# A change to a kernel

A Trainium2 kernel in raw Bass. Each change is traced through the code before it is run; then its result is given, and at the end why.

## The inputs

From the reference program:

~~~python
kernel_name = 'mk_xattn_seq_d2_seqx_r2_f949a3'
~~~

The reference program's inputs, by name, type and shape:

~~~text
x: float32 [8, 100, 640]
ctx_2048: float32 [8, 722, 1024]
fside_S_0: float32 [100]
L0_xattn_Wq: float32 [640, 640]
L0_xattn_Wk: float32 [640, 1024]
L0_xattn_Wv: float32 [640, 1024]
L0_xattn_Wk_ip: float32 [640, 1024]
L0_xattn_Wv_ip: float32 [640, 1024]
L0_xattn_Wo: float32 [640, 640]
L0_xattn_bo: float32 [640]
L1_xattn_Wq: float32 [640, 640]
L1_xattn_Wk: float32 [1024, 640]
L1_xattn_Wv: float32 [1024, 640]
L1_xattn_Wk_ip: float32 [1024, 640]
L1_xattn_Wv_ip: float32 [1024, 640]
L1_xattn_Wout: float32 [640, 640]
L1_xattn_bout: float32 [640]
~~~

## The kernel

This version passes the check below. Parts that the changes do not touch are left out, as marked.

~~~python
from contextlib import ExitStack
import concourse.bass as bass
import numpy as np
from concourse import mybir
ALU = mybir.AluOpType
ACT = mybir.ActivationFunctionType
AX = mybir.AxisListType
F32 = mybir.dt.float32
F32R = mybir.dt.float32r
F16 = mybir.dt.float16
BF16 = mybir.dt.bfloat16
I32 = mybir.dt.int32
RMAX = bass.bass_isa.ReduceOp.max
P = 128
B, S, C, CC = 8, 100, 640, 1024
TOK = 722
H, D = 20, 32
TEXT = 77
IP = TOK - TEXT
LAYERS = 2
HG = P // D
G = H // HG
KT = CC // P
CT = C // P
KEY = 108
NIP = -(-IP // KEY)
NT = 1 + NIP
TP = TEXT + 1
IPP = KEY * NIP
HALF = IPP // 2
LAST = IP - KEY * (NIP - 1)
TOKP = TP + IPP
Q4 = HG * S
VS = 3 * D + 2
PW = Q4 + 32
MT = B * S // 2
STEPS = B * G
EARLY = 2
SC = float(D) ** -0.5
SEM = 0.5
TINY = 1e-30
TOP = 2.0 ** 14
EXP_BITS = 0x7F800000
LOWEST = -3.0e38
def xattn_pair_kernel(nc, ctx_d, x_d, w_d, wq_d, wo_d, bias_d, mask_d, const_d, x1_d, out_d):
    with ExitStack() as stack:
        def sb(name, shape, dt):
            return stack.enter_context(nc.sbuf_tensor(name, shape, dt))
        def psum(name, shape, dt=F32):
            return stack.enter_context(nc.psum_tensor(name, shape, dt))
        def sem(name):
            return stack.enter_context(nc.semaphore(name))
        w_hi = sb("w_hi", [P, 4, KT, C], F16)
        w_lo = sb("w_lo", [P, 4, KT, C], F16)
        c_hi = sb("c_hi", [P, KT, TOKP], F16)
        c_lo = sb("c_lo", [P, KT, TOKP], F16)
        raw = sb("raw", [P, KT * TOKP], F32)
        ctx_raw = raw[:, :].rearrange("p (k t) -> p k t", k=KT)
        xh = raw[:, 0:CT * MT].rearrange("p (c t) -> p c t", c=CT)
        wq = raw[:, CT * MT:CT * MT + CT * C].rearrange("p (k n) -> p k n", k=CT)
        qo = sb("qo", [P, CT, B * S], F32)
        work = sb("work", [P, 2744 + TOKP + 512 + 3 * Q4], F32)
        w_raw = work[:, 0:KT * C]
        vst = work[:, 0:2744].bitcast(BF16).rearrange("p (b t h v) -> p b t h v", b=2, t=NT, h=HG)
        vT = work[:, 2744:2744 + TOKP]
        v_rest = work[:, 2744 + TOKP:2744 + TOKP + 512]
        prob = work[:, 2744 + TOKP + 512:2744 + TOKP + 512 + 3 * Q4].rearrange("p (r q) -> p r q", r=3)
        pwork = sb("pwork", [P, CT * C], F32)
        wo = pwork[:, :].rearrange("p (k n) -> p k n", k=CT)
        sel_raw = pwork[:, 0:2 * KEY]
        p_hi = pwork[:, 0:NT * PW // 2].bitcast(F16).rearrange("p (t q) -> p t q", t=NT)
        p_lo = pwork[:, NT * PW // 2:NT * PW].bitcast(F16).rearrange("p (t q) -> p t q", t=NT)
        k_hi = sb("k_hi", [P, 2, IPP], F32R)
        k_lo = sb("k_lo", [P, 2, IPP], F32R)
        kt32 = sb("kt32", [P, G, TP], F32)
        kt_hi = sb("kt_hi", [P, G, TP], F32R)
        kt_lo = sb("kt_lo", [P, G, TP], F32R)
        q_row = sb("q_row", [P, CT, S], F32)
        qbd = sb("qbd", [P, HG, S], F32)
        q_hi = sb("q_hi", [P, HG, S], F32R)
        q_lo = sb("q_lo", [P, HG, S], F32R)
# ... lines 82 to 88 left out
        bias = sb("bias", [P, LAYERS, CT], F32)
        mask = sb("mask", [S, LAYERS], F32)
        mx = sb("mx", [S, P], F32)
        semq = sb("semq", [S, 2, HALF], F32)
        semk = sb("semk", [KEY, NIP, S], F32)
        ti = sb("ti", [P, 2, HALF], F32)
        pT = sb("pT", [TEXT, S], F32)
        acc = sb("acc", [S, 2, HG, D], F32)
        den = sb("den", [S, 2, HG], F32)
        wscale = sb("wscale", [P, 4], F32)
        winv = sb("winv", [P, 4], F32)
        cs = sb("cs", [P, 8], F32)
        cparts = sb("cparts", [P, KT], F32)
        ws = sb("ws", [P, 4], F32)
# ... lines 103 to 107 left out
        rows = psum("rows", [P, 2, 512])
        st = psum("st", [P, 2, 512])
        pv = psum("pv", [P, 2, 512])
        banks = (bankA, bankB)
        const_in, sel_ok = sem("const_in"), sem("sel_ok")
        w_in, w_chain, w_high, w_low = sem("w_in"), sem("w_chain"), sem("w_high"), sem("w_low")
        ctx_parts = sem("ctx_parts")
        ctx_in, ctx_chain, ctx_high, ctx_low = sem("ctx_in"), sem("ctx_chain"), sem("ctx_high"), sem("ctx_low")
        wq_in, wo_in, xh_in = sem("wq_in"), sem("wo_in"), sem("xh_in")
        x1_out, y_out = sem("x1_out"), sem("y_out")
        lin_full, q_evac, out_evac = sem("lin_full"), sem("q_evac"), sem("out_evac")
        row_full, row_free = sem("row_full"), sem("row_free")
# ... lines 120 to 123 left out
        qrow_ok, qbd_ok, q_high, q_low = sem("qrow_ok"), sem("qbd_ok"), sem("q_high"), sem("q_low")
        s_full, sadd, p_high, p_low = sem("s_full"), sem("sadd"), sem("p_high"), sem("p_low")
        pv_full, pv_read, norm, o_sum = sem("pv_full"), sem("pv_read"), sem("norm"), sem("o_sum")
        probs, pads, inv_ok = sem("probs"), sem("pads"), sem("inv_ok")
        PRIMED = (s_full, pv_full, p_high, p_low, row_free, vt_full, v_res, v_parts, q_low, pv_read, qrow_ok)
        def after(eng, s, n):
            eng.wait_ge(s, n + 1 if s in PRIMED else n)
        def row_uses(l, last):
            names = [(n, 0) for n in ("logit", "ti", "pT", "semq", "semk")] if l else []
            for g in range(G):
                names += [(n, g) for n in ("max0", "max1", "max2", "max3", "shift")]
                if g:
                    names.append(("oT", g - 1))
                if g == G - 3 and not (l and last):
                    names.append(("cmax", g))
            return names + ([] if last else [("kt", 0)]) + [("oT", G - 1)]
        USES = [1 + (B - 1) * len(row_uses(l, False)) + len(row_uses(l, True)) for l in range(LAYERS)]
        def is_last(i):
            return isinstance(i, int) and i == B - 1
        def row_use(l, i, name, g=0):
            if name == "kt" and isinstance(i, int):
                return sum(USES[:l])
            return i * len(row_uses(l, False)) + (sum(USES[:l]) + 1 + row_uses(l, is_last(i)).index((name, g)))
        def step(l, i, g):
            return i * G + (l * STEPS + g)
        block = stack.enter_context(nc.Block())
        @block.sync
        def _(sp):
            sp.dma_start(const[:], const_d[:, 0:P + 3 * HG]).then_inc(const_in, 16)
            sp.dma_start(sel_raw, const_d[:, P + 3 * HG:]).then_inc(const_in, 16)
            sp.dma_start(bias[:], bias_d).then_inc(const_in, 16)
            sp.dma_start(mask[:], mask_d).then_inc(const_in, 16)
            sp.dma_start(raw[:], ctx_d[0]).then_inc(ctx_in, 16)
            def linear_half(l, half, first):
                sp.dma_start(xh, (x1_d if l == LAYERS else x_d)[half]).then_inc(xh_in, 16)
            for l in range(LAYERS):
                sp.wait_ge(ctx_low, KT * (l * B + 1))
                sp.dma_start(wq, wq_d[l]).then_inc(wq_in, 16)
                for half in range(2):
                    if half:
                        sp.wait_ge(q_evac, CT * (2 * l + 1))
                        if l:
                            sp.wait_ge(x1_out, 16)
                    sp.dma_start(xh, x_d[half]).then_inc(xh_in, 16)
                    if l == 1:
                        if half == 0:
                            after(sp, pv_full, STEPS)
                            sp.dma_start(wo, wo_d[0]).then_inc(wo_in, 16)
                        sp.wait_ge(out_evac, CT * (half + 1))
                        sp.dma_start(x1_d[half], xh).then_inc(x1_out, 16)
                sp.wait_ge(q_evac, CT * 2 * (l + 1))
                if l:
                    sp.wait_ge(x1_out, 32)
                with sp.Fori(0, B - l) as i:
                    sp.wait_ge(ctx_low, i * KT + KT * (l * B + 1))
                    sp.dma_start(raw[:], ctx_d[bass.ds(i + 1, 1)].rearrange("o p n -> (o p) n")).then_inc(ctx_in, 16)
            sp.wait_ge(ctx_low, KT * LAYERS * B)
            sp.dma_start(xh, x1_d[0]).then_inc(xh_in, 16)
            after(sp, pv_full, LAYERS * STEPS)
            sp.dma_start(wo, wo_d[1]).then_inc(wo_in, 16)
            for half in range(2):
                if half:
                    sp.wait_ge(y_out, 16)
                    sp.dma_start(xh, x1_d[1]).then_inc(xh_in, 16)
                sp.wait_ge(out_evac, CT * (half + 3))
                sp.dma_start(out_d[half], xh).then_inc(y_out, 16)
            sp.wait_ge(y_out, 32)
        @block.tensor
        def _(pe):
            lin = [0]
            def linear(weight, src, half, evac_of):
                for c in range(CT):
                    n = lin[0]
                    if c >= 2:
                        pe.wait_ge(evac_of, CT * half + c - 1)
                    for k in range(CT):
                        mm = nc.tensor.matmul(banks[n % 2][:, 0:MT], weight[:, k, c * P:(c + 1) * P], src(k),
                                              start=(k == 0), stop=(k == CT - 1))
                    mm.then_inc(lin_full, 1)
                    lin[0] += 1
            def out_phase(l):
                for half in range(2):
                    pe.wait_ge(wo_in, 16 * (l + 1))
                    pe.wait_ge(q_evac, CT * (2 * (l + 1) + (half if l == 0 else 0)))
                    if half and l == 1:
                        pe.wait_ge(out_evac, CT * 3)
                    linear(wo, lambda k: qo[:, k, half * MT:(half + 1) * MT], 2 * l + half, out_evac)
                    if l == 0:
                        q_half(1, half)
            def q_half(l, half):
                pe.wait_ge(wq_in, 16 * (l + 1))
                if l:
                    pe.wait_ge(out_evac, CT * (half + 1))
                else:
                    pe.wait_ge(xh_in, 16 * (half + 1))
                    if half:
                        pe.wait_ge(q_evac, CT)
                linear(wq, lambda k: xh[:, k, :], 2 * l + half, q_evac)
            def pairs(out, hi_lo_w, hi_lo_x, ks=range(KT), each_k=None):
                for k in ks:
                    if each_k:
# ... lines 225 to 229 left out
            def weights(w, g):
                return [lambda k, t=t: t[:, w, k, g * P:(g + 1) * P] for t in (w_hi, w_lo)]
            def tokens(a, b):
                return [lambda k, t=t: t[:, k, a:b] for t in (c_hi, c_lo)]
            def k_text(l, i):
                after(pe, row_free, row_use(l, i, "kt"))
                for g in range(G):
                    mm = pairs(rows[:, 0, g * TP:(g + 1) * TP], weights(0, g), tokens(0, TP))
                mm.then_inc(row_full, 1)
# ... lines 239 to 328 left out
            def o_turn(l, i, g):
                pe.wait_ge(o_sum, step(l, i, g) + 1)
                after(pe, row_free, row_use(l, i, "oT", g))
                nc.tensor.transpose(rows[:, 0, 0:S], acc[:, 0].rearrange("s h d -> s (h d)"),
                                    ident[0:S, 0:S]).then_inc(row_full, 1)
            def project(l, i, g):
                return {
                    "K0": lambda: k_unit(l, i, g, 0), "K1": lambda: k_unit(l, i, g, 1),
                    "K1a": lambda: k_unit(l, i, g, 1, range(0, KT // 2)),
                    "K1b": lambda: k_unit(l, i, g, 1, range(KT // 2, KT)),
                    "V0a": lambda: v_unit(l, i, g, 0, 0), "V0b": lambda: v_unit(l, i, g, 0, 1),
                    "V1a": lambda: v_unit(l, i, g, 1, 0), "V1b": lambda: v_unit(l, i, g, 1, 1),
                    "T0": lambda: v_turn(l, i, g, 0), "T1": lambda: v_turn(l, i, g, 1),
                    "PVa": lambda: weigh(l, i, g - 2, 0), "PVb": lambda: weigh(l, i, g - 2, 1),
                }
# ... lines 344 to 360 left out
                after(pe, row_free, row_use(l, i, "semq"))
# ... lines 362 to 365 left out
                after(pe, row_free, row_use(l, i, "semk"))
# ... lines 367 to 371 left out
            FIRST = {0: ("K0", "K1", "V0a", "V0b", "V1a", "V1b", "T0", "T1"),
                     1: ("V0b", "V1a", "V1b", "", "", "", "T0", "T1")}
            MIDDLE = ("K0", "PVa PVb", "K1", "V0a", "V0b", "V1a V1b", "T0", "T1")
            LAST_STEP = ("", "", "PVa", "", "PVb", "", "", "")
            def row(l, i):
                for g in range(G):
                    unit = project(l, i, g + 1)
                    places = [names.split() for names in
                              (FIRST[l] if g == 0 else LAST_STEP if g == G - 1 else MIDDLE)]
                    def fill(place):
                        for name in places[place]:
                            unit[name]()
                    if g == G - 1 and not is_last(i):
                        places[6], places[7] = ["K0"], ["K1"]
                    if l and g == 0:
                        semantic(l, i, unit)
                    for h in range(HG):
                        fill(h)
                        max_scores(l, i, g, h)
                    fill(4)
                    max_turn(l, i, g)
                    score_tile(l, i, g, 0), score_tile(l, i, g, 1)
                    add_shift(l, i, g, 0), add_shift(l, i, g, 1)
                    if 0 < g < G - 1:
                        o_turn(l, i, g - 1)
                    for j in range(2, NT):
                        if j == 4 and g == G - 3 and not (l and is_last(i)):
                            context_turn(l, i)
                        if j % 2 == 0:
                            fill(5 + (j - 2) // 2)
                        score_tile(l, i, g, j)
                        add_shift(l, i, g, j)
                o_turn(l, i, G - 2)
                if is_last(i):
                    weigh(l, i, G - 1, 0), weigh(l, i, G - 1, 1)
                    o_turn(l, i, G - 1)
                else:
                    k_text(l, i)
                    weigh(l, i, G - 1, 0), weigh(l, i, G - 1, 1)
                    for name in ("V0a", "V0b", "V1a", "T0", "V1b"):
                        unit[name]()
                    o_turn(l, i, G - 1)
                    unit["T1"]()
            pe.wait_ge(const_in, 64)
            for half in range(2):
                q_half(0, half)
            for l in range(LAYERS):
                pe.wait_ge(w_low, 8 * (l + 1))
                pe.wait_ge(q_evac, 2 * CT * (l + 1))
                pe.wait_ge(sel_ok, 2)
                pe.wait_ge(pads, l + 1)
                first = project(l, -1, G)
                first["K0"](), first["K1"]()
                k_text(l, -1)
                for name in ("V0a", "V0b", "V1a", "T0", "V1b", "T1"):
                    first[name]()
                with pe.Fori(0, B - 1) as i:
                    row(l, i)
                row(l, B - 1)
                after(pe, row_free, row_use(l, B - 1, "oT", G - 1) + 1)
                out_phase(l)
        @block.scalar
        def _(act):
            def load_weight(l, w):
                if w or l:
                    act.wait_ge(w_low, 2 * (4 * l + w))
                if l and w == 0:
                    after(act, pv_full, l * STEPS)
                act.dma_start(w_raw, w_d[l * 4 + w]).then_inc(w_in, 16)
            def split_weight(l, w):
                act.wait_ge(w_chain, 6 * (4 * l + w) + 6)
                for n in range(2):
                    a, b = n * KT // 2, (n + 1) * KT // 2
                    nc.scalar.activation(w_hi[:, w, a:b, :].rearrange("p k c -> p (k c)"), w_raw[:, a * C:b * C],
                                         ACT.Copy, scale=wscale[:, w:w + 1]).then_inc(w_high, 1)
            def split_context(k):
                nc.scalar.activation(c_hi[:, k, :], ctx_raw[:, k, :], ACT.Copy, scale=cs[:, 4:5]).then_inc(ctx_high, 1)
            def q_half(l, half):
                for c in range(CT):
                    n = (CT * half + c) if l == 0 else 2 * CT + 2 * CT * half + CT + c
                    act.wait_ge(lin_full, n + 1)
                    nc.scalar.activation(qo[:, c, half * MT:(half + 1) * MT], banks[n % 2][:, 0:MT],
                                         ACT.Copy).then_inc(q_evac, 1)
            def k_text(l, i):
                act.wait_ge(row_full, row_use(l, i, "kt") + 1)
                after(act, s_full, i * G * NT + (l * STEPS + G) * NT)
                nc.scalar.activation(kt32[:].rearrange("p g t -> p (g t)"), rows[:, 0, 0:G * TP], ACT.Copy,
                                     scale=inv[:, 0:1]).then_inc(row_free, 1)
                after(act, row_free, row_use(l, i, "kt") + 1)
                nc.scalar.activation(kt_hi[:], kt32[:], ACT.Copy).then_inc(kt_high, 1)
            def k_unit(l, i, g, c):
                u = step(l, i, g)
                act.wait_ge(k_full, 2 * u + (c + 1))
                if g == G and c == 0:
                    act.wait_ge(inv_ok, i + (l * B + 2))
# ... lines 467 to 506 left out
            def o_turn(l, i, g):
                act.wait_ge(row_full, row_use(l, i, "oT", g) + 1)
                nc.scalar.activation(qo[:, g, bass.ds(i * S, S)], rows[:, 0, 0:S], ACT.Copy).then_inc(row_free, 1)
            def project(l, i, g):
                return (lambda: k_unit(l, i, g, 0), lambda: k_unit(l, i, g, 1), lambda: v_unit(l, i, g, 0),
                        lambda: v_unit(l, i, g, 1), lambda: v_turn(l, i, g, 0), lambda: v_turn(l, i, g, 1))
            def nothing():
                return (lambda: None,) * 6
            def new_units(l, i):
                k0, k1, v0, v1, t0, t1 = project(l, i, G)
                k0(), k1()
                k_text(l, i)
                v0(), t0(), v1()
                if not isinstance(i, int):
                    o_turn(l, i, G - 1)
                t1()
# ... lines 523 to 558 left out
                    o_turn(l, i, G - 1)
                else:
                    new_units(l, i)
            load_weight(0, 0)
            act.wait_ge(ctx_chain, 6)
            for k in range(KT):
                split_context(k)
            for w in range(4):
                split_weight(0, w)
                if w < 3:
                    load_weight(0, w + 1)
                if w == 0:
                    q_half(0, 0)
                if w == 1:
                    q_half(0, 1)
            for l in range(LAYERS):
                new_units(l, -1)
                with act.Fori(0, B - 1) as i:
                    row(l, i)
                row(l, B - 1)
                if l == 0:
                    load_weight(1, 0)
                    q_half(1, 0)
                    split_weight(1, 0)
                    load_weight(1, 1)
                    split_weight(1, 1)
                    load_weight(1, 2)
                    q_half(1, 1)
                    split_weight(1, 2)
                    load_weight(1, 3)
                    split_weight(1, 3)
        @block.gpsimd
        def _(pool):
            def all_max(ap, chain, n):
                pool.wait_ge(chain, n)
                nc.gpsimd.partition_all_reduce(ap[:, 1:2], ap[:, 0:1], P, RMAX).then_inc(chain, 1)
            def ones_and_pads(l):
                for b in range(2):
                    nc.gpsimd.memset(vst[:, b, :, :, 3 * D:VS].rearrange("p t h v -> p (t h) v"), 1.0)
                for p in (p_hi, p_lo):
                    last = nc.gpsimd.memset(p[:, :, Q4:PW], 0.0)
                last.then_inc(pads, 1)
            def q_spread(l, i, g):
                t = step(l, i, g)
                after(pool, q_low, t)
                if g == G:
                    if l and not isinstance(i, int):
                        pool.wait_ge(row_full, row_use(l, i, "logit") + 1)
                    nc.gpsimd.tensor_copy(q_row[:], qo[:, :, bass.ds(i * S + S, S)]).then_inc(qrow_ok, 1)
                    after(pool, qrow_ok, i + (l * B + 2))
                nc.gpsimd.tensor_tensor(qbd[:], q_row[:, g % G, :].unsqueeze(1).to_broadcast([P, HG, S]),
                                        hmask.unsqueeze(2).to_broadcast([P, HG, S]), ALU.mult).then_inc(qbd_ok, 1)
            def v_turn(l, i, g, c):
                u = step(l, i, g)
                after(pool, v_res, 2 * u + (c + 1))
                a, b = (0, 4) if c == 0 else (4, NT)
                n = (b - a) * HG
                rest = v_rest[0:KEY, 0:n * D].rearrange("p (n d) -> p n d", d=D)
                one = ones[0:KEY, 0:1].unsqueeze(2).to_broadcast([KEY, n, D])
                mid, low = (vst[0:KEY, g % G % 2, a:b, :, m * D:(m + 1) * D].rearrange("p t h d -> p (t h) d")
                            for m in (1, 2))
                nc.gpsimd.tensor_tensor(mid, rest, one, ALU.mult).then_inc(v_mid, 1)
                pool.wait_ge(v_mid, 2 * u + (c + 1))
                nc.gpsimd.tensor_tensor(low, rest, mid, ALU.subtract).then_inc(v_parts, 1)
            def new_units(l, i):
                q_spread(l, i, G)
                v_turn(l, i, G, 0), v_turn(l, i, G, 1)
            def row(l, i):
                for g in range(1, G):
                    q_spread(l, i, g)
                    v_turn(l, i, g, 0), v_turn(l, i, g, 1)
                if not is_last(i):
                    new_units(l, i)
            for n, s in enumerate(PRIMED):
                nc.gpsimd.memset(primer[:, n:n + 1], 0.0).then_inc(s, 1)
            all_max(cs, ctx_chain, 1)
            for l in range(LAYERS):
                for w in range(4):
                    all_max(ws, w_chain, 6 * (4 * l + w) + 1)
                pool.wait_ge(w_low, 8 * (l + 1))
                pool.wait_ge(sel_ok, 2)
                if l:
                    pool.wait_ge(out_evac, 2 * CT)
                ones_and_pads(l)
                pool.wait_ge(q_evac, 2 * CT * (l + 1))
                new_units(l, -1)
                with pool.Fori(0, B - 1) as i:
                    row(l, i)
                row(l, B - 1)
        @block.vector
        def _(dve):
            def scale_chain(ap, chain, base, s_out, inv_out):
                dve.wait_ge(chain, base + 2)
                nc.vector.tensor_scalar(ap[:, 2:3], ap[:, 1:2], TINY, None, ALU.max).then_inc(chain, 1)
                dve.wait_ge(chain, base + 3)
                nc.vector.tensor_scalar(ap[:, 3:4].bitcast(I32), ap[:, 2:3].bitcast(I32), EXP_BITS, None,
                                        ALU.bitwise_and).then_inc(chain, 1)
                dve.wait_ge(chain, base + 4)
                nc.vector.tensor_scalar(inv_out, ap[:, 3:4], 1.0 / TOP, None, ALU.mult).then_inc(chain, 1)
                dve.wait_ge(chain, base + 5)
                nc.vector.reciprocal(s_out, inv_out).then_inc(chain, 1)
            def weight(l, w):
                n = 4 * l + w
                dve.wait_ge(w_in, 16 * (n + 1))
                nc.vector.tensor_reduce(ws[:, 0:1], w_raw, AX.X, ALU.max, apply_absolute_value=True).then_inc(w_chain, 1)
                scale_chain(ws, w_chain, 6 * n, wscale[:, w:w + 1], winv[:, w:w + 1])
                for m in range(2):
                    a, b = m * KT // 2, (m + 1) * KT // 2
                    dve.wait_ge(w_high, 2 * n + m + 1)
                    nc.vector.scalar_tensor_tensor(w_lo[:, w, a:b, :].rearrange("p k c -> p (k c)"), w_raw[:, a * C:b * C],
                                                   wscale[:, w:w + 1], w_hi[:, w, a:b, :].rearrange("p k c -> p (k c)"),
                                                   ALU.mult, ALU.subtract).then_inc(w_low, 1)
            def context_part(n, k):
                if k == 0:
                    dve.wait_ge(ctx_in, n * 16 + 16)
                nc.vector.tensor_reduce(cparts[:, k:k + 1], ctx_raw[:, k, :], AX.X, ALU.max,
                                        apply_absolute_value=True).then_inc(ctx_parts, 1)
            def context_max(n):
                dve.wait_ge(ctx_parts, n * KT + KT)
                nc.vector.tensor_reduce(cs[:, 0:1], cparts[:], AX.X, ALU.max).then_inc(ctx_chain, 1)
            def context_turn(l, i):
                dve.wait_ge(row_full, row_use(l, i, "cmax", G - 3) + 1)
                nc.vector.tensor_reduce(cs[:, 1:2], rows[:, 0, 0:P], AX.X, ALU.max).then_inc(ctx_chain, 1)
                dve.wait_ge(ctx_chain, i * 6 + (6 * (l * B + 1) + 2))
                nc.vector.tensor_copy(cs[:, 6:7], cs[:, 1:2]).then_inc(row_free, 1)
            def context_scale(n):
                scale_chain(cs, ctx_chain, n * 6, cs[:, 4:5], cs[:, 5:6])
            def split_context(n, k):
                dve.wait_ge(ctx_high, n * KT + (k + 1))
                nc.vector.scalar_tensor_tensor(c_lo[:, k, :], ctx_raw[:, k, :], cs[:, 4:5], c_hi[:, k, :],
                                               ALU.mult, ALU.subtract).then_inc(ctx_low, 1)
            def out_half(l, half):
                dve.wait_ge(xh_in, 16 * (2 * (l + 1) + half + 1))
                for c in range(CT):
                    n = 2 * CT + (2 * CT * half if l == 0 else 4 * CT + CT * half) + c
                    dve.wait_ge(lin_full, n + 1)
                    nc.vector.scalar_tensor_tensor(xh[:, c, :], banks[n % 2][:, 0:MT], bias[:, l, c:c + 1], xh[:, c, :],
                                                   ALU.add, ALU.add).then_inc(out_evac, 1)
            def k_text(l, i):
                dve.wait_ge(kt_high, i + (l * B + 2))
                nc.vector.tensor_tensor(kt_lo[:], kt32[:], kt_hi[:].bitcast(F32), ALU.subtract).then_inc(kt_low, 1)
            def k_unit(l, i, g, c):
                u = step(l, i, g)
                dve.wait_ge(k_high, 2 * u + (c + 1))
                a, b = c * HALF, (c + 1) * HALF
                nc.vector.scalar_tensor_tensor(k_lo[:, g % G % 2, a:b], banks[c][:, 0:HALF], inv[:, 1:2],
                                               k_hi[:, g % G % 2, a:b].bitcast(F32), ALU.mult, ALU.subtract).then_inc(k_low, 1)
            def v_turn(l, i, g, c):
                u = step(l, i, g)
# ... lines 708 to 711 left out
                nc.vector.tensor_tensor(v_rest[0:KEY, 0:n * P].rearrange("p (n d) -> p n d", d=D),
                                        banks[c][0:KEY, 0:n * P].rearrange("p (n d) -> p n d", d=D),
                                        vst[0:KEY, g % G % 2, a:b, :, 0:D].rearrange("p t h d -> p (t h) d"),
                                        ALU.subtract).then_inc(v_res, 1)
            def q_low_part(l, i, g):
                dve.wait_ge(q_high, step(l, i, g) + 1)
                nc.vector.tensor_tensor(q_lo[:], qbd[:], q_hi[:].bitcast(F32), ALU.subtract).then_inc(q_low, 1)
            def maxima(l, i, g, h):
                dve.wait_ge(row_full, row_use(l, i, f"max{h}", g) + 1)
                if l and h and g == G - 1:
                    after(dve, row_free, row_use(l, i, f"max{h}", g))
                src = proj if g == G - 1 and h % 2 else rows
                nc.vector.tensor_reduce(mx[:, h:h + 1], src[0:S, 0, HALF:HALF + TP], AX.X, ALU.max)
                if l:
                    last = nc.vector.tensor_tensor_reduce(out=ti[0:S], in0=src[0:S, :, 0:HALF], in1=semq[:], scale=1.0,
                                                          scalar=LOWEST, op0=ALU.add, op1=ALU.max,
                                                          accum_out=mx[:, HG + h:HG + h + 1])
                else:
                    last = nc.vector.tensor_reduce(mx[:, HG + h:HG + h + 1], src[0:S, :, 0:HALF], AX.XY, ALU.max)
                last.then_inc(row_free, 1)
            def shift_build(l, i, g):
                dve.wait_ge(row_full, row_use(l, i, "shift", g) + 1)
                after(dve, s_full, step(l, i, g) * NT)
                nc.vector.tensor_tensor(shift[:], rows[:, 0, 0:S].unsqueeze(1).to_broadcast([P, HG, S]),
                                        nmask.unsqueeze(2).to_broadcast([P, HG, S]), ALU.mult).then_inc(row_free, 1)
            def add_semantic(l, i, g, j):
                t = step(l, i, g)
# ... lines 739 to 766 left out
            def project(l, i, g):
                return (lambda: k_unit(l, i, g, 0), lambda: k_unit(l, i, g, 1), lambda: v_turn(l, i, g, 0),
                        lambda: v_turn(l, i, g, 1))
# ... lines 770 to 774 left out
            def new_units(l, i):
                k0, k1, t0, t1 = project(l, i, G)
                k0(), k1()
                k_text(l, i)
                if not isinstance(i, int):
                    normalise(l, i, G - 1)
                t0(), t1()
            def semantic(l, i, k0, k1):
                dve.wait_ge(row_full, row_use(l, i, "logit") + 1)
                nc.vector.tensor_reduce(sm[:, 0:1], rows[0:S, 0, 0:TEXT], AX.X, ALU.max).then_inc(probs, 1)
                dve.wait_ge(probs, i * 5 + 1)
                nc.vector.tensor_scalar(sm[:, 1:2], sm[:, 0:1], -SC, None, ALU.mult).then_inc(probs, 1)
                q_low_part(l, i, 0)
                after(dve, row_free, row_use(l, i, "logit") + 1)
                nc.vector.tensor_reduce(sm[:, 2:3], mx[:, 0:TEXT], AX.X, ALU.add).then_inc(probs, 1)
                dve.wait_ge(probs, i * 5 + 3)
                nc.vector.reciprocal(sm[:, 3:4], sm[:, 2:3]).then_inc(probs, 1)
                dve.wait_ge(probs, i * 5 + 4)
                nc.vector.tensor_scalar(mx[:, 0:TEXT], mx[:, 0:TEXT], sm[:, 3:4], None, ALU.mult).then_inc(probs, 1)
                k0()
                dve.wait_ge(row_full, row_use(l, i, "ti") + 1)
                nc.vector.tensor_scalar(ti[0:TP], rows[0:TP, :, 0:HALF], cs[0:TP, 5:6], cs[0:TP, 5:6],
                                        ALU.mult, ALU.mult).then_inc(row_free, 1)
                dve.wait_ge(row_full, row_use(l, i, "pT") + 1)
                nc.vector.tensor_copy(pT[:], rows[0:TEXT, 0, 0:S]).then_inc(row_free, 1)
                dve.wait_ge(row_full, row_use(l, i, "semq") + 1)
                nc.vector.tensor_scalar(semq[:], rows[0:S, :, 0:HALF], SEM, None, ALU.mult).then_inc(row_free, 1)
                k1()
                dve.wait_ge(row_full, row_use(l, i, "semk") + 1)
                nc.vector.tensor_scalar(semk[:].rearrange("p (b t) q -> p b (t q)", b=2),
                                        rows[0:KEY, :, 0:NIP // 2 * S], SEM, None, ALU.mult).then_inc(row_free, 1)
            def row(l, i):
                for g in range(G):
# ... lines 808 to 855 left out
            dve.wait_ge(const_in, 64)
            nc.vector.tensor_copy(sel[:].rearrange("p a k -> p (a k)"), sel_raw).then_inc(sel_ok, 1)
            nc.vector.memset(mx[:], 0.0).then_inc(sel_ok, 1)
            for k in range(KT):
                context_part(0, k)
            context_max(0)
            context_scale(0)
            for k in range(KT):
                split_context(0, k)
            for l in range(LAYERS):
                for w in range(4):
                    if l and w % 2 == 0:
                        out_half(0, w // 2)
                    weight(l, w)
                dve.wait_ge(w_chain, 24 * (l + 1))
                if l:
                    dve.wait_ge(ctx_low, KT * (B + 1))
                new_scale(l, -1)
                new_units(l, -1)
                with dve.Fori(0, B - 1) as i:
                    row(l, i)
                row(l, B - 1)
            for half in range(2):
                out_half(1, half)
def kernel(x, ctx_2048, fside_S_0, L0_xattn_Wq, L0_xattn_Wk, L0_xattn_Wv, L0_xattn_Wk_ip, L0_xattn_Wv_ip,
           L0_xattn_Wo, L0_xattn_bo, L1_xattn_Wq, L1_xattn_Wk, L1_xattn_Wv, L1_xattn_Wk_ip, L1_xattn_Wv_ip,
           L1_xattn_Wout, L1_xattn_bout):
# ... lines 883 to 914 left out
    ins = [nc.dram_tensor(n, a.shape, mybir.dt.from_np(a.dtype), kind="ExternalInput").ap() for n, a in arrays.items()]
    x1 = nc.dram_tensor("x1_dram", (2, P, CT, MT), F32, kind="Internal").ap()
    out = nc.dram_tensor("out_dram", (2, P, CT, MT), F32, kind="ExternalOutput").ap()
# ... lines 918 to 921 left out
~~~

## The check

Each version is built for the chip and then run in the instruction-level simulator with its race detector on. The run must end, and the outputs must be finite and agree with the reference within bounds. A version can fail by a data race, a semaphore race, a deadlock, NaN or inf, wrong values, a read of memory that it has not written, or a refusal by the build. The simulator fills memory that was never written with NaN and refuses most reads of bytes that still belong to an earlier tile.

## Change 1, to the kernel above

~~~diff
--- before.py
+++ after.py
@@ -35,6 +35,10 @@
 PW = Q4 + 32
 MT = B * S // 2
 STEPS = B * G
+QK = KT // 4
+QW = QK * C
+SLOTS = 6
+ORDER = (1, 0, 2, 3)
 EARLY = 2
 SC = float(D) ** -0.5
 SEM = 0.5
@@ -56,26 +60,31 @@
         c_lo = sb("c_lo", [P, KT, TOKP], F16)
         raw = sb("raw", [P, KT * TOKP], F32)
         ctx_raw = raw[:, :].rearrange("p (k t) -> p k t", k=KT)
-        xh = raw[:, 0:CT * MT].rearrange("p (c t) -> p c t", c=CT)
-        wq = raw[:, CT * MT:CT * MT + CT * C].rearrange("p (k n) -> p k n", k=CT)
         qo = sb("qo", [P, CT, B * S], F32)
         work = sb("work", [P, 2744 + TOKP + 512 + 3 * Q4], F32)
-        w_raw = work[:, 0:KT * C]
+        slots = [work[:, n * QW:(n + 1) * QW] for n in range(4)]
+        slots += [raw[:, CT * C + n * QW:CT * C + (n + 1) * QW] for n in range(2)]
         vst = work[:, 0:2744].bitcast(BF16).rearrange("p (b t h v) -> p b t h v", b=2, t=NT, h=HG)
         vT = work[:, 2744:2744 + TOKP]
         v_rest = work[:, 2744 + TOKP:2744 + TOKP + 512]
         prob = work[:, 2744 + TOKP + 512:2744 + TOKP + 512 + 3 * Q4].rearrange("p (r q) -> p r q", r=3)
         pwork = sb("pwork", [P, CT * C], F32)
         wo = pwork[:, :].rearrange("p (k n) -> p k n", k=CT)
-        sel_raw = pwork[:, 0:2 * KEY]
+        wqs = [wo, raw[:, 0:CT * C].rearrange("p (k n) -> p k n", k=CT)]
         p_hi = pwork[:, 0:NT * PW // 2].bitcast(F16).rearrange("p (t q) -> p t q", t=NT)
         p_lo = pwork[:, NT * PW // 2:NT * PW].bitcast(F16).rearrange("p (t q) -> p t q", t=NT)
         k_hi = sb("k_hi", [P, 2, IPP], F32R)
         k_lo = sb("k_lo", [P, 2, IPP], F32R)
+        extra = sb("extra", [P, 2 * IPP + NIP * S + CT * S], F32)
+        xh = extra[:, 0:CT * MT].rearrange("p (c t) -> p c t", c=CT)
+        semq = extra[0:S, 0:IPP].rearrange("p (b t) -> p b t", b=2)
+        ti = extra[:, IPP:2 * IPP].rearrange("p (b t) -> p b t", b=2)
+        semk = extra[0:KEY, 2 * IPP:2 * IPP + NIP * S].rearrange("p (t q) -> p t q", t=NIP)
+        q_row = extra[:, 2 * IPP + NIP * S:].rearrange("p (c q) -> p c q", c=CT)
         kt32 = sb("kt32", [P, G, TP], F32)
+        sel_raw = kt32[:].rearrange("p g t -> p (g t)")[:, 0:2 * KEY]
         kt_hi = sb("kt_hi", [P, G, TP], F32R)
         kt_lo = sb("kt_lo", [P, G, TP], F32R)
-        q_row = sb("q_row", [P, CT, S], F32)
         qbd = sb("qbd", [P, HG, S], F32)
         q_hi = sb("q_hi", [P, HG, S], F32R)
         q_lo = sb("q_lo", [P, HG, S], F32R)
@@ -89,13 +98,11 @@
         bias = sb("bias", [P, LAYERS, CT], F32)
         mask = sb("mask", [S, LAYERS], F32)
         mx = sb("mx", [S, P], F32)
-        semq = sb("semq", [S, 2, HALF], F32)
-        semk = sb("semk", [KEY, NIP, S], F32)
-        ti = sb("ti", [P, 2, HALF], F32)
         pT = sb("pT", [TEXT, S], F32)
         acc = sb("acc", [S, 2, HG, D], F32)
         den = sb("den", [S, 2, HG], F32)
         wscale = sb("wscale", [P, 4], F32)
+        wparts = sb("wparts", [P, 2, 4], F32)
         winv = sb("winv", [P, 4], F32)
         cs = sb("cs", [P, 8], F32)
         cparts = sb("cparts", [P, KT], F32)
@@ -110,7 +117,9 @@
         pv = psum("pv", [P, 2, 512])
         banks = (bankA, bankB)
         const_in, sel_ok = sem("const_in"), sem("sel_ok")
-        w_in, w_chain, w_high, w_low = sem("w_in"), sem("w_chain"), sem("w_high"), sem("w_low")
+        w_parts = sem("w_parts")
+        w_in = [sem(f"w_in{n}") for n in range(SLOTS)]
+        w_chain, w_high, w_low = sem("w_chain"), sem("w_high"), sem("w_low")
         ctx_parts = sem("ctx_parts")
         ctx_in, ctx_chain, ctx_high, ctx_low = sem("ctx_in"), sem("ctx_chain"), sem("ctx_high"), sem("ctx_low")
         wq_in, wo_in, xh_in = sem("wq_in"), sem("wo_in"), sem("xh_in")
@@ -144,6 +153,10 @@
             if name == "kt" and isinstance(i, int):
                 return sum(USES[:l])
             return i * len(row_uses(l, False)) + (sum(USES[:l]) + 1 + row_uses(l, is_last(i)).index((name, g)))
+        def slot(l, n):
+            return (n + 4 * l) % SLOTS
+        def arrived(l, n):
+            return 16 * sum(slot(a, b) == slot(l, n) for a in range(l + 1) for b in range(16 if a < l else n + 1))
         def step(l, i, g):
             return i * G + (l * STEPS + g)
         block = stack.enter_context(nc.Block())
@@ -154,16 +167,17 @@
             sp.dma_start(bias[:], bias_d).then_inc(const_in, 16)
             sp.dma_start(mask[:], mask_d).then_inc(const_in, 16)
             sp.dma_start(raw[:], ctx_d[0]).then_inc(ctx_in, 16)
-            def linear_half(l, half, first):
-                sp.dma_start(xh, (x1_d if l == LAYERS else x_d)[half]).then_inc(xh_in, 16)
             for l in range(LAYERS):
-                sp.wait_ge(ctx_low, KT * (l * B + 1))
-                sp.dma_start(wq, wq_d[l]).then_inc(wq_in, 16)
+                if l:
+                    sp.wait_ge(ctx_low, KT * (B + 1))
+                sp.dma_start(wqs[l], wq_d[l]).then_inc(wq_in, 16)
                 for half in range(2):
                     if half:
                         sp.wait_ge(q_evac, CT * (2 * l + 1))
                         if l:
                             sp.wait_ge(x1_out, 16)
+                    elif l:
+                        after(sp, s_full, STEPS * NT)
                     sp.dma_start(xh, x_d[half]).then_inc(xh_in, 16)
                     if l == 1:
                         if half == 0:
@@ -172,14 +186,12 @@
                         sp.wait_ge(out_evac, CT * (half + 1))
                         sp.dma_start(x1_d[half], xh).then_inc(x1_out, 16)
                 sp.wait_ge(q_evac, CT * 2 * (l + 1))
-                if l:
-                    sp.wait_ge(x1_out, 32)
+                sp.wait_ge(w_low, 16 * (l + 1))
                 with sp.Fori(0, B - l) as i:
                     sp.wait_ge(ctx_low, i * KT + KT * (l * B + 1))
                     sp.dma_start(raw[:], ctx_d[bass.ds(i + 1, 1)].rearrange("o p n -> (o p) n")).then_inc(ctx_in, 16)
-            sp.wait_ge(ctx_low, KT * LAYERS * B)
+            after(sp, pv_full, LAYERS * STEPS)
             sp.dma_start(xh, x1_d[0]).then_inc(xh_in, 16)
-            after(sp, pv_full, LAYERS * STEPS)
             sp.dma_start(wo, wo_d[1]).then_inc(wo_in, 16)
             for half in range(2):
                 if half:
@@ -218,7 +230,7 @@
                     pe.wait_ge(xh_in, 16 * (half + 1))
                     if half:
                         pe.wait_ge(q_evac, CT)
-                linear(wq, lambda k: xh[:, k, :], 2 * l + half, q_evac)
+                linear(wqs[l], lambda k: xh[:, k, :], 2 * l + half, q_evac)
             def pairs(out, hi_lo_w, hi_lo_x, ks=range(KT), each_k=None):
                 for k in ks:
                     if each_k:
@@ -416,15 +428,17 @@
             for half in range(2):
                 q_half(0, half)
             for l in range(LAYERS):
-                pe.wait_ge(w_low, 8 * (l + 1))
+                pe.wait_ge(w_low, 16 * l + 4)
                 pe.wait_ge(q_evac, 2 * CT * (l + 1))
+                first = project(l, -1, G)
+                first["K0"](), first["K1"]()
+                pe.wait_ge(w_low, 16 * l + 8)
+                k_text(l, -1)
+                pe.wait_ge(w_low, 16 * l + 16)
+                for name in ("V0a", "V0b", "V1a", "T0", "V1b", "T1"):
+                    first[name]()
                 pe.wait_ge(sel_ok, 2)
                 pe.wait_ge(pads, l + 1)
-                first = project(l, -1, G)
-                first["K0"](), first["K1"]()
-                k_text(l, -1)
-                for name in ("V0a", "V0b", "V1a", "T0", "V1b", "T1"):
-                    first[name]()
                 with pe.Fori(0, B - 1) as i:
                     row(l, i)
                 row(l, B - 1)
@@ -432,22 +446,24 @@
                 out_phase(l)
         @block.scalar
         def _(act):
-            def load_weight(l, w):
-                if w or l:
-                    act.wait_ge(w_low, 2 * (4 * l + w))
-                if l and w == 0:
-                    after(act, pv_full, l * STEPS)
-                act.dma_start(w_raw, w_d[l * 4 + w]).then_inc(w_in, 16)
-            def split_weight(l, w):
-                act.wait_ge(w_chain, 6 * (4 * l + w) + 6)
-                for n in range(2):
-                    a, b = n * KT // 2, (n + 1) * KT // 2
-                    nc.scalar.activation(w_hi[:, w, a:b, :].rearrange("p k c -> p (k c)"), w_raw[:, a * C:b * C],
+            def load_quarter(l, n):
+                if n >= SLOTS:
+                    act.wait_ge(w_low, 16 * l + n - SLOTS + 1)
+                w, q = ORDER[n // 4], n % 4
+                act.dma_start(slots[slot(l, n)], w_d[l * 4 + w][:, q * QW:(q + 1) * QW]).then_inc(w_in[slot(l, n)], 16)
+            def split_weight(l, m):
+                w = ORDER[m]
+                act.wait_ge(w_chain, 6 * (4 * l + m) + 6)
+                for n in range(4 * m, 4 * m + 4):
+                    a = n % 4 * QK
+                    nc.scalar.activation(w_hi[:, w, a:a + QK, :].rearrange("p k c -> p (k c)"), slots[slot(l, n)],
                                          ACT.Copy, scale=wscale[:, w:w + 1]).then_inc(w_high, 1)
+                    if n + 5 < 16:
+                        load_quarter(l, n + 5)
             def split_context(k):
                 nc.scalar.activation(c_hi[:, k, :], ctx_raw[:, k, :], ACT.Copy, scale=cs[:, 4:5]).then_inc(ctx_high, 1)
-            def q_half(l, half):
-                for c in range(CT):
+            def q_tiles(l, half, tiles):
+                for c in tiles:
                     n = (CT * half + c) if l == 0 else 2 * CT + 2 * CT * half + CT + c
                     act.wait_ge(lin_full, n + 1)
                     nc.scalar.activation(qo[:, c, half * MT:(half + 1) * MT], banks[n % 2][:, 0:MT],
@@ -559,34 +575,37 @@
                     o_turn(l, i, G - 1)
                 else:
                     new_units(l, i)
-            load_weight(0, 0)
+            for n in range(4):
+                load_quarter(0, n)
             act.wait_ge(ctx_chain, 6)
             for k in range(KT):
                 split_context(k)
-            for w in range(4):
-                split_weight(0, w)
-                if w < 3:
-                    load_weight(0, w + 1)
-                if w == 0:
-                    q_half(0, 0)
-                if w == 1:
-                    q_half(0, 1)
+            act.wait_ge(ctx_low, KT)
+            load_quarter(0, 4)
+            split_weight(0, 0)
+            q_tiles(0, 0, range(CT))
+            split_weight(0, 1)
+            q_tiles(0, 1, range(2))
+            split_weight(0, 2)
+            q_tiles(0, 1, range(2, CT))
+            split_weight(0, 3)
             for l in range(LAYERS):
                 new_units(l, -1)
                 with act.Fori(0, B - 1) as i:
                     row(l, i)
                 row(l, B - 1)
                 if l == 0:
-                    load_weight(1, 0)
-                    q_half(1, 0)
+                    act.wait_ge(ctx_low, KT * (B + 1))
+                    after(act, pv_full, STEPS)
+                    for n in range(5):
+                        load_quarter(1, n)
                     split_weight(1, 0)
-                    load_weight(1, 1)
+                    q_tiles(1, 0, range(1))
                     split_weight(1, 1)
-                    load_weight(1, 2)
-                    q_half(1, 1)
+                    q_tiles(1, 0, range(1, CT))
                     split_weight(1, 2)
-                    load_weight(1, 3)
                     split_weight(1, 3)
+                    q_tiles(1, 1, range(CT))
         @block.gpsimd
         def _(pool):
             def all_max(ap, chain, n):
@@ -604,7 +623,7 @@
                 if g == G:
                     if l and not isinstance(i, int):
                         pool.wait_ge(row_full, row_use(l, i, "logit") + 1)
-                    nc.gpsimd.tensor_copy(q_row[:], qo[:, :, bass.ds(i * S + S, S)]).then_inc(qrow_ok, 1)
+                    nc.gpsimd.tensor_copy(q_row, qo[:, :, bass.ds(i * S + S, S)]).then_inc(qrow_ok, 1)
                     after(pool, qrow_ok, i + (l * B + 2))
                 nc.gpsimd.tensor_tensor(qbd[:], q_row[:, g % G, :].unsqueeze(1).to_broadcast([P, HG, S]),
                                         hmask.unsqueeze(2).to_broadcast([P, HG, S]), ALU.mult).then_inc(qbd_ok, 1)
@@ -635,12 +654,12 @@
             for l in range(LAYERS):
                 for w in range(4):
                     all_max(ws, w_chain, 6 * (4 * l + w) + 1)
-                pool.wait_ge(w_low, 8 * (l + 1))
-                pool.wait_ge(sel_ok, 2)
+                pool.wait_ge(w_low, 16 * (l + 1))
+                pool.wait_ge(q_evac, 2 * CT * (l + 1))
                 if l:
                     pool.wait_ge(out_evac, 2 * CT)
+                    pool.wait_ge(x1_out, 32)
                 ones_and_pads(l)
-                pool.wait_ge(q_evac, 2 * CT * (l + 1))
                 new_units(l, -1)
                 with pool.Fori(0, B - 1) as i:
                     row(l, i)
@@ -657,17 +676,37 @@
                 nc.vector.tensor_scalar(inv_out, ap[:, 3:4], 1.0 / TOP, None, ALU.mult).then_inc(chain, 1)
                 dve.wait_ge(chain, base + 5)
                 nc.vector.reciprocal(s_out, inv_out).then_inc(chain, 1)
-            def weight(l, w):
-                n = 4 * l + w
-                dve.wait_ge(w_in, 16 * (n + 1))
-                nc.vector.tensor_reduce(ws[:, 0:1], w_raw, AX.X, ALU.max, apply_absolute_value=True).then_inc(w_chain, 1)
-                scale_chain(ws, w_chain, 6 * n, wscale[:, w:w + 1], winv[:, w:w + 1])
-                for m in range(2):
-                    a, b = m * KT // 2, (m + 1) * KT // 2
-                    dve.wait_ge(w_high, 2 * n + m + 1)
-                    nc.vector.scalar_tensor_tensor(w_lo[:, w, a:b, :].rearrange("p k c -> p (k c)"), w_raw[:, a * C:b * C],
-                                                   wscale[:, w:w + 1], w_hi[:, w, a:b, :].rearrange("p k c -> p (k c)"),
-                                                   ALU.mult, ALU.subtract).then_inc(w_low, 1)
+            def weight_part(l, n):
+                dve.wait_ge(w_in[slot(l, n)], arrived(l, n))
+                nc.vector.tensor_reduce(wparts[:, n // 4 % 2, n % 4:n % 4 + 1], slots[slot(l, n)], AX.X, ALU.max,
+                                        apply_absolute_value=True).then_inc(w_parts, 1)
+            def weight_scale(l, m):
+                w = ORDER[m]
+                dve.wait_ge(w_parts, 16 * l + 4 * m + 4)
+                nc.vector.tensor_reduce(ws[:, 0:1], wparts[:, m % 2], AX.X, ALU.max).then_inc(w_chain, 1)
+                scale_chain(ws, w_chain, 6 * (4 * l + m), wscale[:, w:w + 1], winv[:, w:w + 1])
+            def weight_low(l, n):
+                w, a = ORDER[n // 4], n % 4 * QK
+                dve.wait_ge(w_high, 16 * l + n + 1)
+                nc.vector.scalar_tensor_tensor(w_lo[:, w, a:a + QK, :].rearrange("p k c -> p (k c)"), slots[slot(l, n)],
+                                               wscale[:, w:w + 1], w_hi[:, w, a:a + QK, :].rearrange("p k c -> p (k c)"),
+                                               ALU.mult, ALU.subtract).then_inc(w_low, 1)
+            def weight(l, m, tiles=()):
+                tiles = iter(tiles)
+                def tile():
+                    for half, c in tiles:
+                        return out_tile(0, half, c)
+                weight_part(l, 4 * m), weight_part(l, 4 * m + 1)
+                tile()
+                weight_part(l, 4 * m + 2)
+                tile()
+                weight_part(l, 4 * m + 3)
+                weight_scale(l, m)
+                tile()
+                weight_low(l, 4 * m), weight_low(l, 4 * m + 1)
+                tile()
+                weight_low(l, 4 * m + 2), weight_low(l, 4 * m + 3)
+                tile()
             def context_part(n, k):
                 if k == 0:
                     dve.wait_ge(ctx_in, n * 16 + 16)
@@ -687,13 +726,12 @@
                 dve.wait_ge(ctx_high, n * KT + (k + 1))
                 nc.vector.scalar_tensor_tensor(c_lo[:, k, :], ctx_raw[:, k, :], cs[:, 4:5], c_hi[:, k, :],
                                                ALU.mult, ALU.subtract).then_inc(ctx_low, 1)
-            def out_half(l, half):
+            def out_tile(l, half, c):
                 dve.wait_ge(xh_in, 16 * (2 * (l + 1) + half + 1))
-                for c in range(CT):
-                    n = 2 * CT + (2 * CT * half if l == 0 else 4 * CT + CT * half) + c
-                    dve.wait_ge(lin_full, n + 1)
-                    nc.vector.scalar_tensor_tensor(xh[:, c, :], banks[n % 2][:, 0:MT], bias[:, l, c:c + 1], xh[:, c, :],
-                                                   ALU.add, ALU.add).then_inc(out_evac, 1)
+                n = 2 * CT + (2 * CT * half if l == 0 else 4 * CT + CT * half) + c
+                dve.wait_ge(lin_full, n + 1)
+                nc.vector.scalar_tensor_tensor(xh[:, c, :], banks[n % 2][:, 0:MT], bias[:, l, c:c + 1], xh[:, c, :],
+                                               ALU.add, ALU.add).then_inc(out_evac, 1)
             def k_text(l, i):
                 dve.wait_ge(kt_high, i + (l * B + 2))
                 nc.vector.tensor_tensor(kt_lo[:], kt32[:], kt_hi[:].bitcast(F32), ALU.subtract).then_inc(kt_low, 1)
@@ -723,7 +761,7 @@
                 src = proj if g == G - 1 and h % 2 else rows
                 nc.vector.tensor_reduce(mx[:, h:h + 1], src[0:S, 0, HALF:HALF + TP], AX.X, ALU.max)
                 if l:
-                    last = nc.vector.tensor_tensor_reduce(out=ti[0:S], in0=src[0:S, :, 0:HALF], in1=semq[:], scale=1.0,
+                    last = nc.vector.tensor_tensor_reduce(out=ti[0:S], in0=src[0:S, :, 0:HALF], in1=semq, scale=1.0,
                                                           scalar=LOWEST, op0=ALU.add, op1=ALU.max,
                                                           accum_out=mx[:, HG + h:HG + h + 1])
                 else:
@@ -798,10 +836,10 @@
                 dve.wait_ge(row_full, row_use(l, i, "pT") + 1)
                 nc.vector.tensor_copy(pT[:], rows[0:TEXT, 0, 0:S]).then_inc(row_free, 1)
                 dve.wait_ge(row_full, row_use(l, i, "semq") + 1)
-                nc.vector.tensor_scalar(semq[:], rows[0:S, :, 0:HALF], SEM, None, ALU.mult).then_inc(row_free, 1)
+                nc.vector.tensor_scalar(semq, rows[0:S, :, 0:HALF], SEM, None, ALU.mult).then_inc(row_free, 1)
                 k1()
                 dve.wait_ge(row_full, row_use(l, i, "semk") + 1)
-                nc.vector.tensor_scalar(semk[:].rearrange("p (b t) q -> p b (t q)", b=2),
+                nc.vector.tensor_scalar(semk.rearrange("p (b t) q -> p b (t q)", b=2),
                                         rows[0:KEY, :, 0:NIP // 2 * S], SEM, None, ALU.mult).then_inc(row_free, 1)
             def row(l, i):
                 for g in range(G):
@@ -860,23 +898,28 @@
                 context_part(0, k)
             context_max(0)
             context_scale(0)
+            for n in range(4):
+                weight_part(0, n)
+            weight_scale(0, 0)
             for k in range(KT):
                 split_context(0, k)
+            for n in range(4):
+                weight_low(0, n)
             for l in range(LAYERS):
-                for w in range(4):
-                    if l and w % 2 == 0:
-                        out_half(0, w // 2)
-                    weight(l, w)
+                for m in range(1 - l, 4):
+                    weight(l, m, [(m // 2, c) for c in range(CT)] if l and m in (0, 3) else ())
                 dve.wait_ge(w_chain, 24 * (l + 1))
                 if l:
                     dve.wait_ge(ctx_low, KT * (B + 1))
+                    dve.wait_ge(x1_out, 32)
                 new_scale(l, -1)
                 new_units(l, -1)
                 with dve.Fori(0, B - 1) as i:
                     row(l, i)
                 row(l, B - 1)
             for half in range(2):
-                out_half(1, half)
+                for c in range(CT):
+                    out_tile(1, half, c)
 def kernel(x, ctx_2048, fside_S_0, L0_xattn_Wq, L0_xattn_Wk, L0_xattn_Wv, L0_xattn_Wk_ip, L0_xattn_Wv_ip,
            L0_xattn_Wo, L0_xattn_bo, L1_xattn_Wq, L1_xattn_Wk, L1_xattn_Wv, L1_xattn_Wk_ip, L1_xattn_Wv_ip,
            L1_xattn_Wout, L1_xattn_bout):
~~~

### Trace

1. Hunks in order.
   - Constants: QK=2, QW=1280, SLOTS=6, ORDER=(1,0,2,3).
   - Memory: weight staging becomes six slots, four in `work` and two in `raw[3200:5760]`. `wqs` is `pwork` for layer 0 and `raw[0:3200]` for layer 1. `extra` holds `xh` over semq, ti, semk and q_row. `sel_raw` moves into kt32; `wparts` is new.
   - Semaphores: `w_parts`, six `w_in`; helpers `slot`, `arrived`.
   - SP: waits for wq, xh, ctx and the tail change.
   - PE: `w_low` thresholds 16l+4, +8, +16; sel_ok and pads waits move after the first units.
   - Scalar: `load_quarter`, quarter splits, `q_tiles`. Pool: waits changed. Vector: weight parts, scale, low, `out_tile` interleaved.

2. Shapes and space. `work` has 5182 words against 4·1280=5120; `raw` has 5808 against 5760. `extra` is 1296+600+500=2396 words; xh takes 2000. The removed tensors are 500+648+600+648=2396 words, so growth is the 32 bytes of `wparts`; the total cannot be formed with lines 82-88 left out. sel_raw needs 216 of kt32's 390 words. The views semq [100,2,324], ti [128,2,324] and q_row [128,5,100] match their uses. The weights stay in SBUF as DMA targets and fp32 operands.

3. Can sel_raw be overwritten in kt32 before its copy? Scalar's first kt32 write waits row_full from PE's k_text, which waits `w_low` 8. Vector issues the sel copy first and the w_low increments much later, with intervening semaphore waits in its FIFO. This also covers PE's later `sel_ok` wait. Closed.

4. Layer 0 start. The wq DMA goes to pwork with no wait; its former tenant sel_raw is gone. Pool's pad memsets into p_hi/p_lo wait `q_evac` 10, so all wq matmuls are over. xh half 1 loads after q_evac 5. q_row sits at words 1896:2396, overlapping xh; Pool writes it after q_evac 10. Pool dropped sel_ok, but q_evac follows PE's `const_in` 64, so hmask and ones have landed.

5. Slot reuse. Quarter n uses (n+4l)%6. For n≥6 the wait is 16l+n-5, exactly the low part of n-6. n=6: w_low 1; n=15: w_low 10. Layer 0 slots 4 and 5 lie in raw: `act.wait_ge(ctx_low, KT)` precedes load 4, and load 5 follows in program order. SP reloads raw after `w_low` 16(l+1). Layer 1 loads 0..4 use slots 4,5,0,1,2 and 5 uses slot 3. The waits before them are ctx_low 72 and pv_full for 40 steps, which free raw and the vst/vT/prob users. wqs[1] occupies raw[0:3200], disjoint from slots 4 and 5.

6. Can DMA increments mix? There is one semaphore per slot, and `arrived` counts cumulatively: slot 4 gets n=4→16, n=10→32, layer 1 n=0→48. Within a layer, the next load into a slot waits for the w_low of the former tenant, whose part waited the former count; layer 1's loads 0..5 follow the ctx_low 72 and pv_full waits of step 5 instead. Closed. This fits what the Trainium skill says in "DMA: Bandwidth & Descriptors": one semaphore per in-flight slot.

7. Scale chain. wparts parity is m%2 and the wait is 16l+4m+4. The chain base is 6(4l+m); Pool's loop counts the same six per matrix regardless of ORDER. Scalar's split m waits base+6, after all four parts waited w_in. wscale and winv are indexed by w. Low waits 16l+n+1 on w_high. Layer 0 performs m=0 before the loop and 1..3 inside (`range(1 - l, 4)`); layer 1 performs 0..3.

8. Deadlock in layer 0? Vector: ctx chain, parts 0..3, scale, ctx splits, then low 0..3. Scalar: ctx splits, wait ctx_low 8, load 4, split 0 with loads 5..8 waiting at most w_low 3 while w_high is already 4. Part 7 was loaded at n=2. q tiles 0..4; split 1; tiles 5,6; PE's c=2 and c=3 need q_evac 6 and 7, which are met, and c=4 waits until after split 2, which needs no PE. It ends.

9. Deadlock in layer 1? Vector m=0: parts 0,1; out tile 0 (xh_in 48, lin_full 11); part 2; tile 1; part 3; scale; tile 2; low 0,1; tile 3; low 2,3; tile 4: five calls for five tiles. SP loads xh as its third (48) after s_full 280 and wo after pv_full. Scalar's split 0 needs w_chain 30, then w_low 17, 18, 19, each produced in turn. q tile n=15 needs out_evac 5, given by tile 4. Split 1 takes parts 4..7, all loaded by then. q tiles 1..4 raise q_evac to 15, and PE starts out half 1 (n=20..24). Vector m=2 depends on split 2, which follows. m=3 uses half 1: xh_in 64 comes from SP after q_evac 15 and x1_out 16. Parts 12..15 are loaded at n=7..10. q_tiles(1,1) has n=25..29, after out_evac 10. Nothing waits in a circle. Scalar's q reads and Vector's out reads sit in banks PE has left, since each phase waits for the other's last evacuation.

10. PE's early start. K0/K1 begin at w_low 4 (matrix 1), k_text at 8 (matrix 0, printed as `weights(0, g)`), and V at 16. That k_unit takes matrix 1 is in left-out lines. ctx_low 8 precedes the low parts on Vector in layer 0; for layer 1 it reached 72 during row 7 and Scalar waited for it. Banks are free by q_evac, and by out_evac in layer 1. Scalar's k_unit for g==G waits inv_ok, which Vector gives in new_scale after the last weight_low; so writes of vT and vst over the work slots follow all slot reads.

11. The pads wait moved. Do Scalar's vst writes now race with Pool's ones memset? The ones cover columns 96:98 of each 98; the high part covers 0:32. The bytes are disjoint, and p_hi/p_lo writes and `weigh` come in rows, after `pads`. A detector that bounds regions coarsely would be the only concern; nothing printed shows one.

12. xh against layer 1 tenants. The s_full 280 wait follows the last q_row read through qbd and the q operands. Pool's q_row write waits `x1_out` 32 and q_evac 20. Vector waits x1_out 32, and ti/semq/semk follow row_full from PE, which has finished reading xh. The tail load waits pv_full for 80 steps, after the last semantic adds and maxima.

13. SP no longer waits x1_out 32 before reading x1_d[1]. Pool waited 32 before pads 2, PE waits pads 2, and SP waits pv_full from PE, so the DRAM write is ordered before the read. x1_d[0] had x1_out 16 directly. xh_in values 80 and 96 match `out_tile(1, half)`.

14. Weighing. No printed line yields a race, a cycle or a wrong count. The riskiest access is the x_d load into `xh` over q_row, closed by `after(sp, s_full, STEPS * NT)`; next is the x1_d[1] read, closed through Pool's `x1_out` wait and `pads`. Residual doubt rests on left-out users and the tight SBUF total. The forecast is a pass.

Verdict before the run: it passes the check (chance of passing: 83 in 100).

### Result

The version passed the check.

## Why change 1 passed

A near version failed with a semaphore race:

~~~text
SemaphoreRace: DVE (I-8808) waits for semaphore $103 w_in >= 16, which can be met by Activation (I-6654) (incremented it to 16) and also by Activation (I-6657) (incremented it to 64): on hardware the wait may pass after either.
~~~

From that version to this one (the hunks that bear on the fault; 2 others are left out):

~~~diff
--- before.py
+++ after.py
@@ -119,5 +119,6 @@
         const_in, sel_ok = sem("const_in"), sem("sel_ok")
         w_parts = sem("w_parts")
-        w_in, w_chain, w_high, w_low = sem("w_in"), sem("w_chain"), sem("w_high"), sem("w_low")
+        w_in = [sem(f"w_in{n}") for n in range(SLOTS)]
+        w_chain, w_high, w_low = sem("w_chain"), sem("w_high"), sem("w_low")
         ctx_parts = sem("ctx_parts")
         ctx_in, ctx_chain, ctx_high, ctx_low = sem("ctx_in"), sem("ctx_chain"), sem("ctx_high"), sem("ctx_low")
@@ -154,5 +155,7 @@
             return i * len(row_uses(l, False)) + (sum(USES[:l]) + 1 + row_uses(l, is_last(i)).index((name, g)))
         def slot(l, n):
-            return slots[(n + (4 if l else 0)) % SLOTS]
+            return (n + 4 * l) % SLOTS
+        def arrived(l, n):
+            return 16 * sum(slot(a, b) == slot(l, n) for a in range(l + 1) for b in range(16 if a < l else n + 1))
         def step(l, i, g):
             return i * G + (l * STEPS + g)
@@ -448,5 +451,5 @@
                     act.wait_ge(w_low, 16 * l + n - SLOTS + 1)
                 w, q = ORDER[n // 4], n % 4
-                act.dma_start(slot(l, n), w_d[l * 4 + w][:, q * QW:(q + 1) * QW]).then_inc(w_in, 16)
+                act.dma_start(slots[slot(l, n)], w_d[l * 4 + w][:, q * QW:(q + 1) * QW]).then_inc(w_in[slot(l, n)], 16)
             def split_weight(l, m):
                 w = ORDER[m]
@@ -675,6 +678,6 @@
                 nc.vector.reciprocal(s_out, inv_out).then_inc(chain, 1)
             def weight_part(l, n):
-                dve.wait_ge(w_in, 16 * (16 * l + n + 1))
-                nc.vector.tensor_reduce(wparts[:, n // 4 % 2, n % 4:n % 4 + 1], slot(l, n), AX.X, ALU.max,
+                dve.wait_ge(w_in[slot(l, n)], arrived(l, n))
+                nc.vector.tensor_reduce(wparts[:, n // 4 % 2, n % 4:n % 4 + 1], slots[slot(l, n)], AX.X, ALU.max,
                                         apply_absolute_value=True).then_inc(w_parts, 1)
             def weight_scale(l, m):
~~~

The weak place is the weight staging, where several quarter loads are in flight at once. The initial loop issues quarters 0 to 3 back to back. With one shared `w_in`, the wait for quarter 0 was `>= 16`, and four DMAs could fill that count. The message says so: DVE's wait for 16 can be met by the increment to 16 and also by another Activation DMA, the one that brought the count to 64. That is the fourth load, so the blamed pair is likely quarters 0 and 3.

The passing version gives each slot its own semaphore, `w_in[slot(l, n)]`, and waits for `arrived(l, n)`, the cumulative count of that slot alone: slot 4 expects 16, 32, 48. Two loads of one slot never overlap, because `act.wait_ge(w_low, 16 * l + n - SLOTS + 1)` holds quarter n until quarter n-6 has been split, and that split followed the earlier arrival wait. Across layers, Scalar's layer 0 rows, and its waits on `ctx_low` and `pv_full` before the layer 1 loads, follow all layer 0 splits.

The rule comes from the message and from the Trainium skill's "DMA: Bandwidth & Descriptors": DMAs need not complete in issue order, and in-flight transfers that are waited for one by one call for one semaphore per slot. The old kernel's single `w_in` was safe because `load_weight` waited `w_low` first, so one load was in flight.

The trace in hindsight. The forecast was right. Step 6 decided it, with step 5's reuse waits: one semaphore per slot, the next load held by `w_low`, slot 4 counting 16, 32, 48.

Steps 10 to 12 rested partly on left-out lines (`k_unit`, `new_scale`, `semantic`, `weigh`, the users of q_row and vst). The pass settles for the simulator the doubts on column overlap in vst, on the space total and on `xh` over its tenants; nothing about the chip was run.

To carry over. When a change puts several DMAs in flight where one was before, check that each increment a wait does not count is ordered after that wait or after the increments it counts; here one semaphore per slot, with slot reuse held by the reader's completion, ensures it.
